# A change to a kernel

A Trainium2 kernel in Tile for eight cores. Each change is traced through the code before it is run; then its result is given, and at the end why.

## The inputs

From the reference program:

~~~python
kernel_name = 'mk_vit_tower_d1_tok_img1024_r4_4554fd'
~~~

The reference program's inputs, by name, type and shape, before any split over the cores:

~~~text
x: bfloat16 [16, 5, 128, 128]
L0_tok_W: bfloat16 [320, 256]
L0_tok_gamma: bfloat16 [256]
L0_attn_Wq: bfloat16 [256, 1024]
L0_attn_Wk: bfloat16 [256, 1024]
L0_attn_Wv: bfloat16 [256, 1024]
L0_attn_Wg: bfloat16 [256, 1024]
L0_attn_Wa: bfloat16 [256, 16]
L0_attn_ba: bfloat16 [16]
L0_attn_Wo: bfloat16 [1024, 256]
L0_attn_gn_w: bfloat16 [1024]
L0_attn_gn_b: bfloat16 [1024]
L0_ffn_w_router: bfloat16 [256, 8]
L0_ffn_w1: bfloat16 [8, 256, 1024]
L0_ffn_b1: bfloat16 [8, 1024]
L0_ffn_w2: bfloat16 [8, 1024, 256]
L0_ffn_b2: bfloat16 [8, 256]
~~~

## The kernel

This version passes the check below.

~~~python
import contextlib
import ml_dtypes
import numpy as np
from concourse import bass, mybir
from concourse.libnrt import PhysicalAddress, get_dma_mask_from_physical, logical_to_physical_core_id
AF = mybir.ActivationFunctionType
ALU = mybir.AluOpType
BF = mybir.dt.bfloat16
F32 = mybir.dt.float32
ALL = (mybir.EngineType.PE, mybir.EngineType.Activation, mybir.EngineType.DVE, mybir.EngineType.Pool, mybir.EngineType.SP)
C = 96
def input_shard_spec():
    return {"x": (("core_a", "core_b", "hbm"), None, None, None)}
def kernel(tc, ins, outs):
    nc = tc.nc
    full = lambda a: a[tuple(slice(None) for _ in a.shape)]
    ins = {k: full(a) for k, a in ins.items()}
    out = full(outs[0])
    x = ins["x"]
    ii = np.arange(128)
    ident_np = np.eye(128, dtype=np.float32)
    bones_np = np.kron(np.eye(2, dtype=np.float32), np.full((64, 64), 1.0 / 128, np.float32))
    icol_np = (1 + ii[:, None]).astype(np.float32)
    mask_np = np.where(ii[:, None] > ii[None, :], np.float32(-1e30), np.float32(0.0))
    tri_np = (ii[:, None] <= ii[None, :]).astype(np.float32)
    iota_np = np.broadcast_to(1 + ii[None, :], (128, 128)).astype(np.float32)
    cf_d = nc.inline_tensor(np.concatenate([ident_np, bones_np, icol_np, np.tile(np.kron(np.eye(8), np.ones((8, 1))), (2, 1))], axis=1).astype(np.float32), name="cst_f")
    cb_d = nc.inline_tensor(
        np.concatenate([ident_np, mask_np, mask_np, tri_np, iota_np, np.ones((128, 128), np.float32), np.roll(ident_np, 64, axis=1)], axis=1).astype(ml_dtypes.bfloat16),
        name="cst_b",
    )
    with (
        tc.manual_schedule(engines={mybir.EngineType.PE, mybir.EngineType.Activation, mybir.EngineType.DVE, mybir.EngineType.Pool, mybir.EngineType.SP}),
        tc.sbuf_pool(name="const", bufs=1) as cp,
        tc.sbuf_pool(name="wts", bufs=1) as wp,
        tc.sbuf_pool(name="act", bufs=1) as ap,
        tc.sbuf_pool(name="work", bufs=3) as wk,
        tc.tile_pool(name="dram", bufs=2, space=bass.MemoryType.DRAM) as dp,
        tc.psum_pool(name="psA", bufs=3) as psA,
        tc.psum_pool(name="psC", bufs=1) as psC,
        contextlib.ExitStack() as late,
    ):
        psB_cm = tc.psum_pool(name="psB", bufs=2)
        psB = psB_cm.__enter__()
        pd = {}
        def switch_psum():
            psB_cm.__exit__(None, None, None)
            pd["D"] = late.enter_context(tc.psum_pool(name="psD", bufs=2, reuse_waits="tile"))
        xt = ap.tile([80, 2, 2048], BF, name="xt", tag="th")
        wt = wp.tile([80, 4, 256], BF, name="wt")
        cb = cp.tile([128, 896], BF, name="cb")
        cf = cp.tile([128, 265], F32, name="cf")
        gam = cp.tile([128, 256], BF, name="gam")
        warm = cp.tile([128, 512], BF, name="warm")
        nc.vector.memset(warm[:], 0.0)
        engs = [nc.sync, nc.scalar]
        wsrc = ins["L0_tok_W"].rearrange("(ci j) d -> ci j d", j=8)
        def load_x(b, c, g, eng):
            src = x[b, c].rearrange("(hp i) w -> i hp w", i=8)
            dst = xt[g * 40 + c * 8 : g * 40 + c * 8 + 8, b].rearrange("p (hp w) -> p hp w", w=128)
            eng.dma_start(out=dst[:, :, 0 : 128 - g], in_=src[:, :, g:128])
        nc.gpsimd.dma_start(out=gam[:], in_=ins["L0_tok_gamma"].unsqueeze(0).to_broadcast([128, 256]))
        for g in range(2):
            nc.gpsimd.dma_start(out=wt[g * 40 : g * 40 + 40], in_=wsrc[:, g::2, :])
        for b in range(2):
            for c in range(5):
                for g in range(2):
                    load_x(b, c, g, nc.gpsimd if b == 1 and c == 4 else (nc.sync, nc.scalar)[g])
        nc.scalar.dma_start(out=cb[:], in_=cb_d[:, :])
        wa = wp.tile([128, 2, 32], BF, name="wa")
        nc.vector.memset(wa[:], 0.0)
        wa_n = wp.tile([128, 2, 16], BF, name="wa_n")
        ba_p = cp.tile([1, 32], BF, name="ba_p")
        nc.vector.memset(ba_p[:], 0.0)
        ba_n = cp.tile([1, 16], BF, name="ba_n")
        nc.gpsimd.dma_start(out=wa_n[:], in_=ins["L0_attn_Wa"].rearrange("(k p) n -> p k n", p=128))
        nc.gpsimd.dma_start(out=ba_n[:], in_=ins["L0_attn_ba"].unsqueeze(0))
        for par in range(2):
            nc.gpsimd.tensor_copy(wa[:, :, 8 * par : 8 * par + 8], wa_n[:, :, par::2])
            nc.gpsimd.tensor_copy(ba_p[:, 8 * par : 8 * par + 8], ba_n[:, par::2])
        nc.gpsimd.dma_start(out=cf[:], in_=cf_d[:, :])
        vec = cp.tile([80, 128], BF, name="vec")
        nc.gpsimd.dma_start(out=vec[0:64, :], in_=ins["L0_ffn_b1"].rearrange("e (m p) -> (e m) p", p=128))
        nc.gpsimd.dma_start(out=vec[64:72, :], in_=ins["L0_attn_gn_w"].rearrange("(m p) -> m p", p=128))
        nc.gpsimd.dma_start(out=vec[72:80, :], in_=ins["L0_attn_gn_b"].rearrange("(m p) -> m p", p=128))
        wr_b = cp.tile([128, 2, 8], BF, name="wr_b")
        nc.gpsimd.dma_start(out=wr_b[:], in_=ins["L0_ffn_w_router"].rearrange("(k p) n -> p k n", p=128))
        b2_b = cp.tile([8, 256], BF, name="b2_b")
        nc.gpsimd.dma_start(out=b2_b[:], in_=ins["L0_ffn_b2"][:, :])
        wq = {}
        for nm in ("Wq", "Wk", "Wv", "Wg"):
            wq[nm] = wp.tile([128, 2, 1024], BF, name="w_" + nm)
            nc.sync.dma_start(out=wq[nm][:], in_=ins["L0_attn_" + nm].rearrange("(k p) n -> p k n", p=128))
        wo = wp.tile([128, 8, 256], BF, name="wo")
        w1 = wp.tile([128, 8, 2, 1024], BF, name="w1")
        w2 = wp.tile([128, 8, 8, 256], BF, name="w2")
        def load_late():
            nc.sync.dma_start(out=wo[:], in_=ins["L0_attn_Wo"].rearrange("(m p) n -> p m n", p=128))
            for e in range(8):
                nc.sync.dma_start(out=w1[:, e], in_=ins["L0_ffn_w1"][e].rearrange("(k p) n -> p k n", p=128))
                nc.sync.dma_start(out=w2[:, e], in_=ins["L0_ffn_w2"][e].rearrange("(m p) n -> p m n", p=128))
        identf, bones, icol, hmask = cf[:, 0:128], cf[:, 128:256], cf[:, 256:257], cf[:, 257:265]
        identb, maskb, tri = cb[:, 0:128], cb[:, 128:384].rearrange("p (a c) -> p a c", a=2), cb[:, 384:512]
        iota, onesb, rollb = cb[:, 512 : 512 + C], cb[:, 640:768], cb[:, 768:896]
        nhalf = cp.tile([128, 8], F32, name="nhalf")
        nc.gpsimd.memset(nhalf[:], -0.5)
        LR = ap.tile([128, 2, 2, 256], BF, name="LR")
        pc6 = ap.tile([64, 8, 2, 256], BF, name="pc6", tag="D1")
        nc.vector.memset(pc6[:, 0:6], 1.0)
        nc.vector.memset(pc6[:, 6:8], 0.0)
        for a_ in range(2):
            nc.vector.memset(pc6[:, 6 + a_, 0, 128 * a_ + 64 : 128 * a_ + 128], -1e30)
            nc.vector.memset(pc6[:, 6 + a_, 1, 128 * a_ : 128 * a_ + 64], 1.0)
        ones = cp.tile([64, 256], F32, name="ones")
        nc.vector.memset(ones[:], 1.0)
        gnw = cp.tile([128, 2, 8], F32, name="gnw")
        b1f = cp.tile([128, 8, 8], F32, name="b1f")
        wrf = cp.tile([128, 2, 8], F32, name="wrf")
        def prep_vec():
            vps = psA.tile([128, 80], BF, name="vps", tag="ps")
            nc.tensor.transpose(vps[:], vec[:], identb[0:80, 0:80])
            nc.vector.tensor_copy(b1f[:].rearrange("p e m -> p (e m)"), vps[:, 0:64])
            nc.vector.tensor_scalar_mul(gnw[:].rearrange("p a m -> p (a m)"), vps[:, 64:80], 0.5)
        h = ap.tile([128, 4, 256], F32, name="h")
        xnT = ap.tile([128, 2, 512], BF, name="xnT")
        qk = ap.tile([128, 8, 2, 512], BF, name="qk")
        v = ap.tile([128, 4, 1024], BF, name="v")
        th = ap.tile([128, 8, 512], BF, name="th")
        oT = ap.tile([128, 8, 512], BF, name="oT", tag="oT")
        D = {0: ap.tile([128, 16, 384], BF, name="D0", tag="D0")}
        def rstd(dst, var):
            nc.gpsimd.tensor_tensor(dst, var, nhalf[:, 0:1], ALU.pow)
        def center_router():
            cps = psA.tile([128, 8], F32, name="cps", tag="ps")
            for k in range(2):
                nc.tensor.matmul(cps[:], onesb, wr_b[:, k, :], start=(k == 0), stop=(k == 1))
            for k in range(2):
                nc.vector.scalar_tensor_tensor(wrf[:, k, :], cps[:], -1.0 / 256, wr_b[:, k, :], ALU.mult, ALU.add)
        def act_table(fn):
            d_ = wk.tile([128, 1], F32, name="dummy", bufs=1)
            nc.scalar.activation(d_[:], warm[:, 0:1], fn)
        def warm_pe(n, late=False):
            wps = psC.tile([128, 512], F32, name="wmp", tag="acc")
            for _ in range(n):
                nc.tensor.matmul(wps[:], warm[:, 0:128], warm[:], start=True, stop=True)
        emb = {}
        def embed_mm(b):
            e2_ps = psB.tile([128, 2, 512], F32, name="e_ps", tag="psb")
            for i in range(2):
                for s in range(4):
                    nc.tensor.matmul(e2_ps[:, i, 0:256], xt[:, b, i * 1024 + 2 * s : i * 1024 + 2 * s + 1017 : 8], wt[:, s, :], start=(s == 0), stop=(s == 3))
            emb[b] = e2_ps
        def embed_st(b):
            st = wk.tile([128, 2, 6], F32, name="st", bufs=2)
            for i in range(2):
                nc.vector.bn_stats(st[:, i], emb[b][:, i, 0:256])
            emb[b] = emb[b], st
        def embed_front(b):
            e2_ps, st = emb[b]
            mv = wk.tile([128, 2, 2], F32, name="mv", bufs=2)
            ve = wk.tile([128, 2], F32, name="ve", bufs=2)
            us = []
            for i in range(2):
                nc.vector.bn_aggr(mv[:, i], st[:, i])
            for i in range(2):
                u = wk.tile([128, 256], F32, name="u", tag="u", bufs=4)
                us.append(u)
                nc.vector.scalar_tensor_tensor(u[:], e2_ps[:, i, 0:256], mv[:, i, 0:1], gam[:], ALU.subtract, ALU.mult)
            nc.vector.tensor_scalar_add(ve[:], mv[:, :, 1], 1e-5)
            st2 = wk.tile([128, 2, 6], F32, name="st2", bufs=2)
            mv2 = wk.tile([128, 2, 2], F32, name="mv2", bufs=2)
            w_ = wk.tile([128, 2], F32, name="w_", bufs=2)
            for i in range(2):
                nc.vector.bn_stats(st2[:, i], us[i][:])
            for i in range(2):
                nc.vector.bn_aggr(mv2[:, i], st2[:, i])
            nc.vector.scalar_tensor_tensor(w_[:], ve[:], 1e-5, mv2[:, :, 1], ALU.mult, ALU.add)
            r1 = wk.tile([128, 2], F32, name="r1", bufs=2)
            s2 = wk.tile([128, 2], F32, name="s2", bufs=2)
            nc.gpsimd.tensor_tensor(s2[:], w_[:], nhalf[:, 0:2], ALU.pow)
            nc.gpsimd.tensor_tensor(r1[:], ve[:], nhalf[:, 0:2], ALU.pow)
            emb[b] = us, mv2, s2, r1
        def embed_back(b):
            us, mv2, s2, r1 = emb[b]
            xns = []
            for i in range(2):
                xn = wk.tile([128, 256], BF, name="xn")
                xns.append(xn)
                nc.vector.tensor_scalar(xn[:], us[i][:], mv2[:, i, 0:1], s2[:, i : i + 1], ALU.subtract, ALU.mult)
            x_ps = psA.tile([128, 2, 2, 128], BF, name="x_ps", tag="ps")
            for i in range(2):
                for k in range(2):
                    nc.tensor.transpose(x_ps[:, k, i, :], xns[i][:, k * 128 : k * 128 + 128], identb)
            (nc.scalar.copy if b == 0 else nc.vector.tensor_copy)(xnT[:, :, b * 256 : b * 256 + 256], x_ps[:].rearrange("p k i c -> p k (i c)"))
            for i in range(2):
                nc.gpsimd.tensor_scalar_mul(h[:, 2 * b + i, :], us[i][:], r1[:, i : i + 1])
        scr = dp.tile([2, 16, 8, 2, 256], BF, name="scr")
        def decay_prep(b):
            q = slice(32 * b, 32 * b + 32)
            a_ps = psA.tile([64, 256], F32, name="a_ps", tag="ps")
            for k in range(2):
                nc.tensor.matmul(a_ps[q], wa[:, k, :], xnT[:, k, b * 256 : b * 256 + 256], start=(k == 0), stop=False)
            nc.tensor.matmul(a_ps[q], ba_p[:], cb[0:1, 640:768].unsqueeze(1).to_broadcast([1, 2, 128]), start=False, stop=True)
            sp = wk.tile([64, 256], F32, name="sp", bufs=1)
            nc.scalar.activation(sp[q], a_ps[q], AF.Softplus)
            return sp
        def decay_chain(b, sp):
            q = slice(32 * b, 32 * b + 32)
            cum = wk.tile([64, 256], F32, name="cum", bufs=1)
            nc.vector.tensor_tensor_scan(cum[q], ones[q], sp[q], 0.0, ALU.mult, ALU.add)
            res = wk.tile([64, 256], F32, name="res", tag="sp", bufs=1)
            eng = nc.vector if b == 0 else nc.gpsimd
            eng.tensor_copy(pc6[q, 0, 0], cum[q])
            eng.tensor_tensor(res[q], cum[q], pc6[q, 0, 0], ALU.subtract)
            eng.tensor_copy(pc6[q, 1, 0], res[q])
            eng.tensor_tensor(res[q], res[q], pc6[q, 1, 0], ALU.subtract)
            eng.tensor_copy(pc6[q, 2, 0], res[q])
            if b == 0:
                decay_fin(b)
        def decay_fin(b):
            q = slice(32 * b, 32 * b + 32)
            nc.vector.tensor_scalar_mul(pc6[q, 3:6, 1], pc6[q, 0:3, 0], -1.0)
            nc.sync.dma_start(out=scr[b], in_=pc6[32 * b : 32 * b + 16])
            nc.sync.dma_start(out=LR[:, b].rearrange("p l x -> p (l x)"), in_=scr[b].rearrange("h k l x -> (h k) (l x)"))
        Lh = {}
        def l_build(b, i, eng):
            Lh[b, i] = wk.tile([128, 256], BF, name="Lh", bufs=8)
            eng.tensor_scalar_mul(Lh[b, i][:], LR[:, b, 0, :], hmask[:, i : i + 1])
        def qk_mm(b, mp):
            bs = slice(b * 256, b * 256 + 256)
            p = psB.tile([128, 2, 512], F32, name="qk_ps", tag="psb")
            for j in range(2):
                m = 2 * mp + j
                for i, nm in enumerate(("Wq", "Wk")):
                    for k in range(2):
                        nc.tensor.matmul(p[:, j, i * 256 : i * 256 + 256], wq[nm][:, k, m * 128 : m * 128 + 128], xnT[:, k, bs], start=(k == 0), stop=(k == 1))
            nc.scalar.activation(qk[:, 2 * mp : 2 * mp + 2, :, bs], p[:].rearrange("p j (i x) -> p j i x", i=2), AF.Silu)
        def qk1_mm(m, tag="ps"):
            p = (psA if tag == "ps" else pd["D"]).tile([128, 512], F32, name="qk1_ps", tag=tag)
            for i, nm in enumerate(("Wq", "Wk")):
                for k in range(2):
                    nc.tensor.matmul(p[:, i * 256 : i * 256 + 256], wq[nm][:, k, m * 128 : m * 128 + 128], xnT[:, k, 256:512], start=(k == 0), stop=(k == 1))
            tq = wk.tile([128, 512], F32, name="tq", bufs=2)
            nc.scalar.activation(tq[:], p[:], AF.Tanh, scale=0.5)
            qk1[m] = p, tq
        qk1 = {}
        def qk1_st(m):
            p, tq = qk1[m]
            nc.vector.scalar_tensor_tensor(qk[:, m, :, 256:512], tq[:].rearrange("p (i x) -> p i x", i=2), 1.0, p[:].rearrange("p (i x) -> p i x", i=2), ALU.add, ALU.mult)
        def v_mm(t, hf, eng=None, tag="ps"):
            p = (psA if tag == "ps" else pd["D"]).tile([128, 512], F32, name="v_ps", tag=tag)
            for k in range(2):
                nc.tensor.matmul(p[:], xnT[:, k, t * 128 : t * 128 + 128], wq["Wv"][:, k, hf * 512 : hf * 512 + 512], start=(k == 0), stop=(k == 1))
            (nc.scalar.copy if eng else nc.vector.tensor_copy)(v[:, t, hf * 512 : hf * 512 + 512], p[:])
        def g_mm(b, m, tag="ps"):
            bs = slice(b * 256, b * 256 + 256)
            p = (psA if tag == "ps" else pd["D"]).tile([128, 512], F32, name="g_ps", tag=tag)
            for k in range(2):
                nc.tensor.matmul(p[:, 0:256], wq["Wg"][:, k, m * 128 : m * 128 + 128], xnT[:, k, bs], start=(k == 0), stop=(k == 1))
            nc.scalar.activation(th[:, m, bs], p[:, 0:256], AF.Tanh, scale=0.5)
        def d_pair(b, i):
            if b not in D:
                D[b] = ap.tile([128, 16, 384], BF, name="D1", tag="D1")
            dps = [psA.tile([128, 512], F32, name="dps", tag="ps") for _ in range(2)]
            for g in range(2):
                for j in range(2):
                    q = slice(64 * j, 64 * j + 64)
                    dg = dps[j][:].rearrange("p (a c) -> p a c", c=256)[:, :, 64 * (j ^ g) : 64 * (j ^ g) + 64]
                    nc.tensor.matmul(dg, (rollb if g else identb)[q, :], maskb[q, :, q], start=(g == 0), stop=False, skip_group_check=True)
            Lt, Rt = Lh[b, i], LR[:, b, 1]
            for a in range(2):
                for j in range(2):
                    q = slice(64 * j, 64 * j + 64)
                    nc.tensor.matmul(dps[j][:, 256 * a : 256 * a + 256 - 128 * a], Lt[q, 128 * a : 128 * a + 128], Rt[q, 128 * a : 256], start=False, stop=a == 1, skip_group_check=True)
            for j in range(2):
                nc.scalar.activation(D[b][:, 2 * i + j, :], dps[j][:, 0:384], AF.Exp)
        ost = {}
        As, Sp = {}, {}
        def att_s0(b, m):
            bs = slice(b * 256, b * 256 + 256)
            if m == 0:
                ost[b] = wk.tile([128, 8, 6], F32, name="ost", bufs=2)
            if b == 0:
                sps2 = psB.tile([128, 2, 512], F32, name="sps", tag="psb")
                sps = [sps2[:, 0], sps2[:, 1], sps2]
            else:
                sps = [pd["D"].tile([128, 512], F32, name="sps1", tag="pse") for _ in range(2)]
            for hh in range(2):
                ps_ = slice(64 * hh, 64 * hh + 64)
                q_ = qk[ps_, m, 0, bs]
                k_ = qk[ps_, m, 1, bs]
                nc.tensor.matmul(sps[hh][:, 0:256], k_[:, 0:128], q_, start=True, stop=True)
                nc.tensor.matmul(sps[hh][:, 256:384], k_[:, 128:256], q_[:, 128:256], start=True, stop=True)
            As[b, m] = sps
        def att_s(b, m):
            att_s0(b, m)
            att_a(b, m)
        def att_a(b, m, hs=(0, 1)):
            if 0 in hs:
                Sp[b, m] = As[b, m]
                As[b, m] = wk.tile([128, 2, 384], BF, name="A", bufs=4)
            sps, A = Sp[b, m], As[b, m]
            if b == 0:
                nc.vector.tensor_tensor(A[:], sps[2][:, :, 0:384], D[b][:, 2 * m : 2 * m + 2, :], ALU.mult)
            else:
                for hh in hs:
                    nc.vector.tensor_tensor(A[:, hh], sps[hh][:, 0:384], D[b][:, 2 * m + hh, :], ALU.mult)
        def att_o(b, m, st=True):
            bs = slice(b * 256, b * 256 + 256)
            A = As[b, m]
            ops = (psC if b == 0 else psA).tile([128, 512], F32, name="ops", tag="acc" if b == 0 else "ps")
            for hh in range(2):
                hd = 2 * m + hh
                po = slice(64 * hh, 64 * hh + 64)
                nc.tensor.matmul(ops[po, 0:256], v[:, 2 * b, hd * 64 : hd * 64 + 64], A[:, hh, 0:256], start=True, stop=False, skip_group_check=True)
                nc.tensor.matmul(ops[po, 128:256], v[:, 2 * b + 1, hd * 64 : hd * 64 + 64], A[:, hh, 256:384], start=False, stop=True, skip_group_check=True)
            nc.scalar.copy(oT[:, m, bs], ops[:, 0:256])
            if st:
                att_t(b, m)
        def att_t(b, m):
            nc.vector.bn_stats(ost[b][:, m, :], oT[:, m, b * 256 : b * 256 + 256])
        gn_st = {}
        def gn_a(b, g):
            bs = slice(b * 256, b * 256 + 256)
            ms = slice(4 * g, 4 * g + 4)
            o3 = ost[b][:, ms].rearrange("p m (e s) -> p e m s", s=3)
            Y = wk.tile([128, 2, 4, 2], F32, name="Y", bufs=2)
            nc.vector.tensor_copy(Y[:, :, :, 0], o3[:, :, :, 1])
            msq = wk.tile([128, 2, 4], F32, name="msq", bufs=2)
            nc.vector.tensor_tensor(msq[:], o3[:, :, :, 1], o3[:, :, :, 1], ALU.mult)
            nc.vector.scalar_tensor_tensor(Y[:, :, :, 1], o3[:, :, :, 2], 1.0 / 128, msq[:], ALU.mult, ALU.add)
            gn_st[b, g] = Y
        def gn_b(b, g):
            Y = gn_st[b, g]
            gps = psA.tile([128, 4, 2], F32, name="gps", tag="ps")
            for e in range(2):
                nc.tensor.matmul(gps[:].rearrange("p m s -> p (m s)"), bones, Y[:, e].rearrange("p m s -> p (m s)"), start=(e == 0), stop=(e == 1))
            gn_st[b, g] = gps
        def gn_b2(b, g):
            gps = gn_st[b, g]
            gm = wk.tile([128, 4, 2], F32, name="gm", bufs=2)
            nc.vector.tensor_copy(gm[:], gps[:])
            gv = wk.tile([128, 4], F32, name="gv", bufs=2)
            nc.vector.tensor_tensor(gv[:], gm[:, :, 0], gm[:, :, 0], ALU.mult)
            nc.vector.scalar_tensor_tensor(gv[:], gm[:, :, 1], 1e-5 if b == 0 else 16e-5, gv[:], ALU.add, ALU.subtract)
            gr = wk.tile([128, 4], F32, name="gr", bufs=2)
            nc.gpsimd.tensor_tensor(gr[:], gv[:], nhalf[:, 0:4], ALU.pow)
            mg = wk.tile([128, 4], F32, name="mg", bufs=2)
            nc.vector.tensor_tensor(mg[:], gm[:, :, 0], gnw[:, 0, 4 * g : 4 * g + 4], ALU.mult)
            gn_st[b, g] = mg, gr
        def gn_c(b, g):
            ms = slice(4 * g, 4 * g + 4)
            mg, gr = gn_st[b, g]
            gs = wk.tile([128, 4], F32, name="gs", bufs=2)
            nc.vector.tensor_tensor(gs[:], gr[:], gnw[:, 0, ms], ALU.mult)
            gb = wk.tile([128, 4], F32, name="gb", bufs=2)
            nc.vector.tensor_tensor(gb[:], gr[:], mg[:], ALU.mult)
            nc.vector.tensor_tensor(gb[:], gnw[:, 1, ms], gb[:], ALU.subtract)
            gn_st[b, g] = gs, gb
        def gn_m(b, g, i, act=False):
            bs = slice(b * 256, b * 256 + 256)
            gs, gb = gn_st[b, g]
            m = 4 * g + i
            on = wk.tile([128, 256], BF, name="on")
            if act:
                nc.scalar.activation(on[:], oT[:, m, bs], AF.Identity, bias=gb[:, i : i + 1], scale=gs[:, i : i + 1])
            else:
                nc.vector.tensor_scalar(on[:], oT[:, m, bs], gs[:, i : i + 1], gb[:, i : i + 1], ALU.mult, ALU.add)
            ons[b, m] = on
        def gn_g(b, g, i):
            bs = slice(b * 256, b * 256 + 256)
            m = 4 * g + i
            nc.vector.scalar_tensor_tensor(oT[:, m, bs], th[:, m, bs], 1.0, ons[b, m][:], ALU.add, ALU.mult)
        ons = {}
        def gn_ms(b, g, r, acts=()):
            for i in r:
                gn_m(b, g, i, i in acts)
                if i - 1 in r:
                    gn_g(b, g, i - 1)
            gn_g(b, g, r[-1])
        x2 = ap.tile([128, 4, 256], BF, name="x2")
        wgt = ap.tile([128, 4, 8], BF, name="wgt")
        sel = ap.tile([128, 4, 8], BF, name="sel")
        pm = ap.tile([128, 4, 8], F32, name="pm")
        pmb = ap.tile([128, 4, 8], BF, name="pmb")
        rt = {}
        def router_wo(b, g):
            if g == 0:
                rt[b] = pd["D"].tile([128, 2, 256], F32, name="wo_ps", tag="psd" if b == 0 else "pse")
            p = rt[b]
            for m in range(4 * g, 4 * g + 4):
                for i in range(2):
                    t = 2 * b + i
                    nc.tensor.matmul(p[:, i], oT[:, m, t * 128 : t * 128 + 128], wo[:, m, :], start=(m == 0 and i == 0), stop=(m == 7), skip_group_check=True)
        rr = {}
        def r_a0(b):
            p = rt[b]
            for i in range(2):
                t = 2 * b + i
                nc.vector.tensor_tensor(h[:, t, :], p[:, i], h[:, t, :], ALU.add)
        def r_a(b):
            st = wk.tile([128, 2, 6], F32, name="st", bufs=2)
            xp = (psA if b else pd["D"]).tile([128, 2, 2, 128], F32, name="xp", tag="ps" if b else "psd")
            for i in range(2):
                for k in range(2):
                    nc.tensor.transpose(xp[:, i, k, :], h[:, 2 * b + i, k * 128 : k * 128 + 128], identf)
            mv = wk.tile([128, 2, 2], F32, name="mv", bufs=2)
            ve = wk.tile([128, 2], F32, name="ve", bufs=2)
            xTt = wk.tile([128, 2, 2, 128], F32, name="xTt", bufs=1)
            xT0, xT1 = xTt[:, 0], xTt[:, 1]
            for i in range(2):
                nc.vector.bn_stats(st[:, i], h[:, 2 * b + i, :])
            for i in range(2):
                nc.vector.bn_aggr(mv[:, i], st[:, i])
            nc.vector.tensor_copy(xTt[:], xp[:])
            nc.vector.tensor_scalar_add(ve[:], mv[:, :, 1], 1e-5)
            r1 = wk.tile([128, 2], F32, name="r1", bufs=2)
            nc.gpsimd.tensor_tensor(r1[:], ve[:], nhalf[:, 0:2], ALU.pow)
            rr[b] = mv, r1, (xT0, xT1)
        def r_b(b):
            mv, r1, xTf = rr[b]
            lp = (psA if b else pd["D"]).tile([128, 2, 8], F32, name="lp", tag="ps" if b else "psd")
            for i in range(2):
                for k in range(2):
                    nc.tensor.matmul(lp[:, i], xTf[i][:, k, :], wrf[:, k, :], start=(k == 0), stop=(k == 1))
            rr[b] = mv, r1, lp
        def r_c(b):
            mv, r1, lp = rr[b]
            ts = slice(2 * b, 2 * b + 2)
            lg = lp
            mx = wk.tile([128, 2, 8], F32, name="mx", bufs=1)
            for i in range(2):
                nc.vector.max(mx[:, i], lg[:, i])
            dd = wk.tile([128, 2, 8], F32, name="dd", bufs=1)
            nc.vector.tensor_tensor(dd[:], lg[:], mx[:, :, 0:1].to_broadcast([128, 2, 8]), ALU.subtract)
            nc.vector.memset(mx[:, :, 2:8], 3e38)
            rep = wk.tile([128, 2, 8], F32, name="rep", bufs=1)
            for i in range(2):
                nc.vector.match_replace(rep[:, i], mx[:, i], lg[:, i], 3.2e38)
            nc.vector.tensor_tensor(sel[:, ts, :], rep[:], lg[:], ALU.not_equal)
            nmr = wk.tile([128, 2], F32, name="nmr", bufs=1)
            nc.vector.scalar_tensor_tensor(nmr[:], mv[:, :, 0], -1.0, r1[:], ALU.mult, ALU.mult)
            nc.scalar.activation(x2[:, 2 * b, :], h[:, 2 * b, :], AF.Identity, bias=nmr[:, 0:1], scale=r1[:, 0:1])
            nc.gpsimd.tensor_scalar(x2[:, 2 * b + 1, :], h[:, 2 * b + 1, :], mv[:, 1, 0:1], r1[:, 1:2], ALU.subtract, ALU.mult)
            nc.vector.tensor_tensor(dd[:], dd[:], r1[:].unsqueeze(2).to_broadcast([128, 2, 8]), ALU.mult)
            tt = wk.tile([128, 2, 8], F32, name="tt", bufs=1)
            nc.scalar.activation(tt[:], dd[:], AF.Tanh, scale=0.5)
            rt[b] = tt
        def r_d(b):
            ts = slice(2 * b, 2 * b + 2)
            pp = (psA if b else psC).tile([128, 2, 8], F32, name="pp", tag="ps" if b else "acc")
            nc.tensor.matmul(pp[:, 0], tri, sel[:, 2 * b, :], start=True, stop=True)
            nc.tensor.matmul(pp[:, 1], tri, sel[:, 2 * b + 1, :], start=True, stop=False)
            nc.tensor.matmul(pp[:, 1], onesb, sel[:, 2 * b, :], start=False, stop=True)
            nc.vector.tensor_tensor(pm[:, ts, :], pp[:], sel[:, ts, :], ALU.mult)
            rr[b] = pp
            Pm = ap.tile([128, 16 * C + 2048], BF, name="P", tag=f"D{b}")
            P[b] = Pm[:, 0 : 16 * C].rearrange("p (t e c) -> p t e c", t=2, e=8)
            PB[b] = Pm[:, 16 * C :].rearrange("p (e x) -> p e x", e=8)
            ex_p(b, 0, nc.vector)
            for e in range(1, 8):
                ex_p(b, e, nc.vector if e == 1 else nc.gpsimd)
            nc.vector.tensor_copy(pmb[:, ts, :], pm[:, ts, :])
            nc.vector.tensor_reduce(cmax[:, b : b + 1], rr[b][:, 1], mybir.AxisListType.X, ALU.max)
            if b == 1:
                nc.vector.tensor_scalar(flag[:], cmax[:, 0:1], cmax[:, 1:2], float(C), ALU.max, ALU.is_gt)
        def pos_rows(b):
            tp = psA.tile([8, 2, 128], BF, name="tp", tag="ps")
            for tt in range(2):
                nc.tensor.transpose(tp[:, tt], pmb[:, 2 * b + tt, :], identb)
            pT = wk.tile([8, 256], BF, name="pT", bufs=1)
            nc.vector.tensor_copy(pT[:], tp[:].rearrange("p t x -> p (t x)"))
            sc = dp.tile([1, 2048], BF, name="sc")
            nc.sync.dma_start(out=sc[0].rearrange("(e x) -> e x", e=8), in_=pT[:])
            nc.sync.dma_start(out=PB[b].rearrange("p e x -> p (e x)"), in_=sc[:].to_broadcast([128, 2048]))
        def router_weights(b):
            ts = slice(2 * b, 2 * b + 2)
            tt = rt[b]
            dn = wk.tile([128, 2, 8], F32, name="dn", bufs=1)
            nc.vector.tensor_scalar(dn[:], tt[:], -1.0, 1.0, ALU.mult, ALU.add)
            nc.vector.reciprocal(dn[:], dn[:])
            ex = wk.tile([128, 2, 8], F32, name="ex", bufs=1)
            se = wk.tile([128, 2], F32, name="se", bufs=1)
            nc.vector.scalar_tensor_tensor(ex[:], tt[:], 1.0, dn[:], ALU.add, ALU.mult)
            nc.vector.tensor_reduce(se[:], ex[:], mybir.AxisListType.X, ALU.add)
            nc.vector.reciprocal(se[:], se[:])
            nc.vector.tensor_tensor(ex[:], ex[:], sel[:, ts, :], ALU.mult)
            nc.vector.tensor_tensor(wgt[:, ts, :], ex[:], se[:].unsqueeze(2).to_broadcast([128, 2, 8]), ALU.mult)
        P, PT, PB, acc, wTs = {}, {}, {}, {}, {}
        cmax = cp.tile([128, 2], F32, name="cmax")
        flag = cp.tile([128, 1], mybir.dt.int32, name="flag")
        def overflow(tag):
            pt = lambda shape, dt: pd["D"].tile(shape, dt, name="ovp", tag=tag)
            fv = nc.values_load(flag[127:128, 0:1], engines=ALL, min_val=0, max_val=1)
            with tc.If(fv > 0, label="ov"):
                xT2 = ap.tile([128, 2, 512], BF, name="xT2", tag="oT")
                for t in range(4):
                    xps = pt([128, 2, 128], BF)
                    for k in range(2):
                        nc.tensor.transpose(xps[:, k], x2[:, t, k * 128 : k * 128 + 128], identb)
                    nc.vector.tensor_copy(xT2[:, :, t * 128 : t * 128 + 128], xps[:])
                wov = wk.tile([128, 4, 8], F32, name="wov", bufs=1)
                nc.vector.scalar_tensor_tensor(wov[:], pm[:], float(C), wgt[:], ALU.is_gt, ALU.mult)
                hD = ap.tile([128, 8, 512], BF, name="hD", tag="th")
                with tc.For_i(0, 8, 1) as e:
                    for m in range(8):
                        hps = pt([128, 512], F32)
                        for k in range(2):
                            nc.tensor.matmul(hps[:], w1[:, bass.ds(e, 1), k, m * 128 : m * 128 + 128].rearrange("p a n -> p (a n)"), xT2[:, k, :], start=(k == 0), stop=(k == 1))
                        nc.scalar.activation(hD[:, m, :], hps[:], AF.Gelu_apprx_tanh, bias=b1f[:, bass.ds(e, 1), m])
                    for t in range(4):
                        yps = pt([128, 256], F32)
                        for m in range(8):
                            nc.tensor.matmul(yps[:], hD[:, m, t * 128 : t * 128 + 128], w2[:, bass.ds(e, 1), m, :].rearrange("p a n -> p (a n)"), start=(m == 0), stop=(m == 7))
                        nc.vector.scalar_tensor_tensor(h[:, t, :], yps[:], wov[:, t, bass.ds(e, 1)], h[:, t, :], ALU.mult, ALU.add)
        def dispatch(b):
            acc[b] = psC.tile([128, 512], F32, name="acc", tag="acc")[:].rearrange("p (t d) -> p t d", t=2)
            wps = psA.tile([8, 2, 128], BF, name="wps", tag="ps")
            for tt in range(2):
                nc.tensor.transpose(wps[:, tt], wgt[:, 2 * b + tt, :], identb)
            wT = wk.tile([8, 2, 128], BF, name="wT", bufs=2)
            nc.vector.tensor_copy(wT[:], wps[:])
            wTs[b] = wT
        def dispatch2(b):
            wT = wTs[b]
            for tt in range(2):
                nc.tensor.matmul(acc[b][:, tt], wT[:, tt], b2_b[:], start=(tt == 0), stop=False, skip_group_check=True)
        def ex_p(b, e, eng):
            for tt in range(2):
                t = 2 * b + tt
                eng.tensor_scalar(P[b][:, tt, e, :], iota, pm[:, t, e : e + 1], None, ALU.is_equal)
        xg, hT = {}, {}
        def ex_pt(b, e2):
            PT[b, e2] = wk.tile([C, 2, 256], BF, name="PT", bufs=2)
            nc.vector.tensor_scalar(PT[b, e2][:], PB[b][0:C, 2 * e2 : 2 * e2 + 2, :], icol[0:C], None, ALU.is_equal)
        def ex_gather(b, e, act=False):
            gp = psA.tile([128, 2, C], F32, name="gp", tag="ps")
            for k in range(2):
                for tt in range(2):
                    nc.tensor.matmul(gp[:, k], x2[:, 2 * b + tt, k * 128 : k * 128 + 128], P[b][:, tt, e, :], start=(tt == 0), stop=(tt == 1))
            xg[b, e] = wk.tile([128, 2, C], BF, name="xg")
            (nc.scalar.copy if act else nc.vector.tensor_copy)(xg[b, e][:], gp[:])
        def ex_w1(b, e, hf):
            hp = pd["D"].tile([128, 4, 128], F32, name="hp", tag="pse" if b == 1 and e % 2 else "psd")
            if hf == 0:
                hT[b, e] = wk.tile([128, 8, C], BF, name="hT")
            for m in range(4):
                for k in range(2):
                    c0 = (4 * hf + m) * 128
                    nc.tensor.matmul(hp[:, m, 0:C], w1[:, e, k, c0 : c0 + 128], xg[b, e][:, k], start=(k == 0), stop=(k == 1))
            for m in range(4):
                nc.scalar.activation(hT[b, e][:, 4 * hf + m, :], hp[:, m, 0:C], AF.Gelu_apprx_tanh, bias=b1f[:, e, 4 * hf + m : 4 * hf + m + 1])
        ys = {}
        def ex_w2(b, e):
            yp = psA.tile([C, 512], F32, name="yp", tag="ps")
            for m in range(8):
                nc.tensor.matmul(yp[:, 0:256], hT[b, e][:, m, :], w2[:, e, m, :], start=(m == 0), stop=(m == 7))
            for tt in range(2):
                nc.tensor.matmul(yp[:, 256:257], P[b][:, tt, e, :], wgt[:, 2 * b + tt, e : e + 1], start=(tt == 0), stop=(tt == 1))
            ys[b, e] = wk.tile([C, 256], BF, name="y")
            nc.vector.tensor_scalar(ys[b, e][:], yp[:, 0:256], yp[:, 256:257], None, ALU.mult)
        def ex_scatter(b, e):
            for tt in range(2):
                nc.tensor.matmul(acc[b][:, tt], PT[b, e // 2][:, e % 2, tt * 128 : tt * 128 + 128], ys[b, e][:], start=False, stop=(e == 7), skip_group_check=True)
        def expert_step(b, i, hook=lambda s: None):
            if i < 8:
                if i < 7 and (b, i) != (0, 0):
                    ex_gather(b, i + 1, b == 0 and i < 4)
                ex_w1(b, i, 0)
                if (b, i) == (0, 0):
                    ex_gather(b, 1, True)
                hook(0)
                ex_w1(b, i, 1)
            if 1 <= i < 8 and i % 2 == 1 and (b, i) != (1, 1):
                ex_pt(b, i // 2)
            if (b, i) == (1, 2):
                dispatch2(b)
            if i >= 2 and (b, i) != (1, 8):
                ex_scatter(b, i - 2)
            hook(1)
            if b == 1 and i == 0:
                router_weights(b)
            if 1 <= i <= 8:
                ex_w2(b, i - 1)
            if (b, i) == (1, 8):
                ex_scatter(b, i - 2)
            if b == 1 and i == 1:
                dispatch(b)
                ex_pt(b, 0)
            hook(2)
        ov = out.rearrange("b s d -> (b s) d").rearrange("(r t p) d -> p r t d", r=8, p=128)
        def finish(b):
            mine = [ap.tile([128, 256], BF, name=f"mine{b}{tt}") for tt in range(2)]
            ev = ap.tile([128, 2, 8, 256], BF, name=f"every{b}", tag="qk" if b == 0 else "v")
            every = [ev[:, 0], ev[:, 1]]
            if b == 1:
                nc.gpsimd.memset(ev[:], 0.0)
            for tt in range(2):
                if b == 0:
                    nc.gpsimd.tensor_copy(mine[tt][:], h[:, tt, :])
                else:
                    nc.vector.tensor_tensor(mine[tt][:], acc[b][:, tt], h[:, 2 * b + tt, :], ALU.add)
            if b == 0:
                with tc.collective(replica_groups=[list(range(8))], shared_outs=[ev[:]], sems=2) as cc:
                    for tt in range(2):
                        cc.remote_dma_broadcast_einops(every[tt], mine[tt][:], remote_sem=cc.sems[tt], repeat="R p f -> S p R f")
                    for tt in range(2):
                        cc.wait_inc(cc.sems[tt], 16, acquire=[every[tt]])
            else:
                pieces = [(tt, slice(64 * q, 64 * q + 64)) for tt in range(2) for q in range(2)]
                with tc.collective(replica_groups=[list(range(8))], shared_outs=[ev[:]], sems=4) as cc:
                    for arm in tc.SwitchCoreId([mybir.EngineType.Pool]):
                        lg = arm.logical % 128
                        near = [logical_to_physical_core_id(lg - lg % 8 + q, arm.pa.node_id, trn_type="TRN2") for q in range(8)]
                        pa = PhysicalAddress.from_phys(near[0])
                        mask = get_dma_mask_from_physical(arm.pa.phys, near[0])
                        arrivals = sum(bin(get_dma_mask_from_physical(q, near[0])).count("1") for q in near)
                        for n, (tt, ps) in enumerate(pieces):
                            cc.remote_dma(every[tt][ps, lg % 8], mine[tt][ps], remote_sem=cc.sems[n], pid=pa.pnc, routing_id=arm.pa.rid, dma_engine_mask=mask)
                        if lg % 8 == 0:
                            for n, (tt, ps) in enumerate(pieces):
                                cc.wait_inc(cc.sems[n], arrivals, acquire=[every[tt][ps]])
                for n, (tt, ps) in enumerate(pieces):
                    (nc.scalar if n % 2 == 0 else nc.sync).dma_start(out=ov[ps, :, 2 * b + tt], in_=every[tt][ps])
                return
            for tt in range(2):
                nc.sync.dma_start(out=ov[:, :, 2 * b + tt], in_=every[tt])
        act_table(AF.Softplus)
        warm_pe(11)
        embed_mm(0)
        embed_st(0)
        warm_pe(5)
        embed_mm(1)
        embed_front(0)
        warm_pe(4)
        embed_back(0)
        embed_st(1)
        embed_front(1)
        warm_pe(2)
        sp0 = decay_prep(0)
        qk_mm(0, 0)
        qk_mm(0, 1)
        decay_chain(0, sp0)
        qk_mm(0, 2)
        embed_back(1)
        qk_mm(0, 3)
        center_router()
        prep_vec()
        qk_mm(1, 0)
        for hf in range(2):
            v_mm(0, hf)
        sp1 = decay_prep(1)
        for hf in range(2):
            v_mm(1, hf)
        act_table(AF.Exp)
        decay_chain(1, sp1)
        for m in range(4):
            g_mm(0, m)
        for i in range(6):
            l_build(0, i, nc.vector)
        for i in range(10):
            if i < 8:
                d_pair(0, i)
            if i < 2:
                l_build(0, i + 6, nc.vector)
                warm_pe(2)
            if i == 2:
                decay_fin(1)
                load_late()
            if 2 <= i < 6:
                g_mm(0, i + 2)
            if 3 <= i < 8:
                l_build(1, i - 3, nc.gpsimd)
            if i == 7:
                gn_b(0, 0)
                gn_b2(0, 0)
            if 1 <= i < 9:
                att_s(0, i - 1)
            if i == 8:
                d_pair(1, 0)
            if i >= 2:
                att_o(0, i - 2)
            if i == 5:
                gn_a(0, 0)
        switch_psum()
        v_mm(2, 0, 1, "pse")
        d_pair(1, 1)
        warm_pe(2)
        gn_c(0, 0)
        gn_a(0, 1)
        gn_b(0, 1)
        gn_m(0, 0, 0)
        gn_b2(0, 1)
        for i in range(5, 8):
            l_build(1, i, nc.gpsimd)
        gn_m(0, 0, 1)
        for i in range(2):
            gn_g(0, 0, i)
        for i in range(2, 4):
            gn_m(0, 0, i)
        for i in range(2, 4):
            gn_g(0, 0, i)
        v_mm(3, 0, 1, "pse")
        warm_pe(1)
        d_pair(1, 2)
        router_wo(0, 0)
        gn_c(0, 1)
        gn_ms(0, 1, range(0, 4), (1, 3))
        qk1_mm(2, "pse")
        d_pair(1, 3)
        warm_pe(1)
        router_wo(0, 1)
        qk1_st(2)
        d_pair(1, 4)
        v_mm(2, 1, 1, "pse")
        r_a0(0)
        r_a(0)
        d_pair(1, 5)
        v_mm(3, 1, 1, "pse")
        d_pair(1, 6)
        r_b(0)
        d_pair(1, 7)
        act_table(AF.Gelu_apprx_tanh)
        warm_pe(2)
        r_c(0)
        r_d(0)
        att_s0(1, 0)
        warm_pe(2)
        ex_gather(0, 0)
        pos_rows(0)
        warm_pe(1)
        att_a(1, 0)
        router_weights(0)
        gpos = [(0, 2), (1, 2), (2, 1), (2, 2), (3, 1), (3, 2), (4, 0), (4, 1)]
        def hook0(i):
            def f(s):
                n = 2 * i + s
                if s < 2:
                    if 0 < n < 9:
                        att_o(1, n - 1, False)
                    if n < 7:
                        att_s(1, n + 1)
                    if 1 < n < 10:
                        att_t(1, n - 2)
                if (i, s) == (0, 2):
                    dispatch(0)
                if (i, s) == (1, 2):
                    dispatch2(0)
                if s < 2 and n < 5:
                    qk1_mm(n + 3)
                    qk1_st(n + 3)
                if (i, s) in gpos:
                    g_mm(1, gpos.index((i, s)))
                if (i, s) == (2, 2):
                    gn_a(1, 0)
                if (i, s) == (3, 0):
                    gn_b(1, 0)
                    gn_b2(1, 0)
                if (i, s) == (3, 2):
                    gn_c(1, 0)
                    gn_ms(1, 0, range(0, 2))
                if (i, s) == (4, 0):
                    gn_ms(1, 0, range(2, 4))
                if (i, s) == (4, 1):
                    gn_a(1, 1)
                if (i, s) == (4, 2):
                    router_wo(1, 0)
                if (i, s) == (4, 2):
                    gn_b(1, 1)
                    gn_b2(1, 1)
                if (i, s) == (5, 0):
                    gn_c(1, 1)
                    gn_ms(1, 1, range(0, 2))
                if (i, s) == (5, 2):
                    gn_ms(1, 1, range(2, 4))
                if (i, s) == (6, 1):
                    router_wo(1, 1)
                if (i, s) == (6, 2):
                    r_a0(1)
                    r_a(1)
                if (i, s) == (7, 0):
                    r_b(1)
                if (i, s) == (7, 0):
                    r_c(1)
                if (i, s) == (7, 1):
                    r_d(1)
                if (i, s) == (7, 2):
                    pos_rows(1)
            return f
        for i in range(8):
            expert_step(0, i, hook0(i))
        ex_gather(1, 0)
        expert_step(0, 8)
        expert_step(1, 0)
        expert_step(0, 9)
        nc.vector.tensor_tensor(h[:, 0:2, :], acc[0], h[:, 0:2, :], ALU.add)
        for i in range(1, 10):
            expert_step(1, i, lambda s: overflow('pse') if (i, s) == (2, 0) else None)
            if i == 2:
                finish(0)
        finish(1)
~~~

## The check

Each version is built for the chip and then run in the instruction-level simulator with its race detector on. The run must end, and the outputs must be finite and agree with the reference within bounds. A version can fail by a data race, a semaphore race, a deadlock, NaN or inf, wrong values, a read of memory that it has not written, or a refusal by the build. The simulator fills memory that was never written with NaN and refuses most reads of bytes that still belong to an earlier tile. Tile gives a tile its slot at its first write; tiles of one tag take their slots in the order in which the code first writes them, while other ready work may be reordered; a deadlock over slots is found when the kernel is built.

## Change 1, to the kernel above

~~~diff
--- before.py
+++ after.py
@@ -140,7 +140,7 @@
             d_ = wk.tile([128, 1], F32, name="dummy", bufs=1)
             nc.scalar.activation(d_[:], warm[:, 0:1], fn)
         def warm_pe(n, late=False):
-            wps = psC.tile([128, 512], F32, name="wmp", tag="acc")
+            wps = (psA if late else psC).tile([128, 512], F32, name="wmp", tag="ps" if late else "acc")
             for _ in range(n):
                 nc.tensor.matmul(wps[:], warm[:, 0:128], warm[:], start=True, stop=True)
         emb = {}
@@ -408,11 +408,14 @@
             ve = wk.tile([128, 2], F32, name="ve", bufs=2)
             xTt = wk.tile([128, 2, 2, 128], F32, name="xTt", bufs=1)
             xT0, xT1 = xTt[:, 0], xTt[:, 1]
+            if b:
+                nc.vector.tensor_copy(xTt[:], xp[:])
             for i in range(2):
                 nc.vector.bn_stats(st[:, i], h[:, 2 * b + i, :])
+            if b == 0:
+                nc.vector.tensor_copy(xTt[:], xp[:])
             for i in range(2):
                 nc.vector.bn_aggr(mv[:, i], st[:, i])
-            nc.vector.tensor_copy(xTt[:], xp[:])
             nc.vector.tensor_scalar_add(ve[:], mv[:, :, 1], 1e-5)
             r1 = wk.tile([128, 2], F32, name="r1", bufs=2)
             nc.gpsimd.tensor_tensor(r1[:], ve[:], nhalf[:, 0:2], ALU.pow)
@@ -667,8 +670,6 @@
             if i == 2:
                 decay_fin(1)
                 load_late()
-            if 2 <= i < 6:
-                g_mm(0, i + 2)
             if 3 <= i < 8:
                 l_build(1, i - 3, nc.gpsimd)
             if i == 7:
@@ -679,38 +680,42 @@
             if i == 8:
                 d_pair(1, 0)
             if i >= 2:
-                att_o(0, i - 2)
+                att_o(0, i - 2, i < 9)
             if i == 5:
                 gn_a(0, 0)
+            if i == 8:
+                warm_pe(2, True)
+        gn_c(0, 0)
+        gn_m(0, 0, 0)
+        att_t(0, 7)
         switch_psum()
+        g_mm(0, 4, "pse")
+        g_mm(0, 5, "pse")
+        d_pair(1, 1)
+        gn_a(0, 1)
+        gn_m(0, 0, 1)
         v_mm(2, 0, 1, "pse")
-        d_pair(1, 1)
-        warm_pe(2)
-        gn_c(0, 0)
-        gn_a(0, 1)
         gn_b(0, 1)
-        gn_m(0, 0, 0)
         gn_b2(0, 1)
         for i in range(5, 8):
             l_build(1, i, nc.gpsimd)
-        gn_m(0, 0, 1)
+        warm_pe(1)
         for i in range(2):
             gn_g(0, 0, i)
         for i in range(2, 4):
             gn_m(0, 0, i)
         for i in range(2, 4):
             gn_g(0, 0, i)
-        v_mm(3, 0, 1, "pse")
-        warm_pe(1)
         d_pair(1, 2)
+        g_mm(0, 6, "pse")
+        g_mm(0, 7, "pse")
         router_wo(0, 0)
         gn_c(0, 1)
         gn_ms(0, 1, range(0, 4), (1, 3))
-        qk1_mm(2, "pse")
+        v_mm(3, 0, 1, "pse")
         d_pair(1, 3)
         warm_pe(1)
         router_wo(0, 1)
-        qk1_st(2)
         d_pair(1, 4)
         v_mm(2, 1, 1, "pse")
         r_a0(0)
@@ -720,15 +725,16 @@
         d_pair(1, 6)
         r_b(0)
         d_pair(1, 7)
+        qk1_mm(2, "pse")
+        warm_pe(1)
+        r_c(0)
         act_table(AF.Gelu_apprx_tanh)
-        warm_pe(2)
-        r_c(0)
         r_d(0)
+        qk1_st(2)
+        warm_pe(1, True)
         att_s0(1, 0)
-        warm_pe(2)
         ex_gather(0, 0)
         pos_rows(0)
-        warm_pe(1)
         att_a(1, 0)
         router_weights(0)
         gpos = [(0, 2), (1, 2), (2, 1), (2, 2), (3, 1), (3, 2), (4, 0), (4, 1)]
@@ -770,13 +776,12 @@
                     gn_b2(1, 1)
                 if (i, s) == (5, 0):
                     gn_c(1, 1)
-                    gn_ms(1, 1, range(0, 2))
                 if (i, s) == (5, 2):
-                    gn_ms(1, 1, range(2, 4))
+                    gn_ms(1, 1, range(0, 4))
                 if (i, s) == (6, 1):
                     router_wo(1, 1)
+                    r_a0(1)
                 if (i, s) == (6, 2):
-                    r_a0(1)
                     r_a(1)
                 if (i, s) == (7, 0):
                     r_b(1)
~~~

### Trace

1. Hunks in order.
   - `warm_pe`: with `late` true, the tile comes from psA tag "ps" instead of psC tag "acc".
   - `r_a`: the copy of `xp` into `xTt` runs before `bn_stats` for b=1, and between `bn_stats` and `bn_aggr` for b=0.
   - Main loop: `g_mm(0, 4..7)` is removed; `att_o(0, 7)` skips its statistics; `warm_pe(2, True)` is added at i=8.
   - After the loop: `gn_c(0,0)`, `gn_m(0,0,0)` and `att_t(0,7)` precede `switch_psum()`. Four `g_mm` calls on "pse" are spread behind it, and `v_mm(2,0)`, `v_mm(3,0)`, `gn_a(0,1)` and some warm-ups move.
   - Router part: `qk1_mm(2)` goes behind `d_pair(1,7)`; `qk1_st(2)` behind `r_d(0)`; the Gelu `act_table` behind `r_c(0)`; one late warm-up precedes `att_s0(1,0)`.
   - `hook0`: `gn_ms(1,1)` becomes one call of four at (5,2), and `r_a0(1)` moves to (6,1).

2. PSUM total. psA has 3 banks, psC 1, and psB 2 tiles of 2 banks, which makes 8. After the switch, psD has two tags of 2 banks, again 8. The new calls use existing tags, and no tile exceeds [128,512] F32, or 2 KiB. The bank count stays at 8.

3. Late warm-up at i=8. psA order there is dps, dps of `d_pair(0,7)` and `gps` at i=7, then two dps of `d_pair(1,0)` and the warm tile. Can the warm tile starve? It needs one of the three slots, such as that of `gps`, which `gn_b2(0,0)` releases through `nc.vector.tensor_copy(gm[:], gps[:])`. That DVE instruction is written at i=7 and needs only the matmuls of `gn_b(0,0)`. The warm tile has no reader, so its release depends on PE alone. `d_pair(1,1)` then needs two free slots, such as those of the two dps of `d_pair(1,0)`; their `AF.Exp` reads are already queued on ACT. No circular wait appears.

4. Statistics of m=7. `att_o(0, i - 2, i < 9)` gives st true for m=0..6 (i=2..8) and false for m=7 (i=9). Does `gn_a(0,1)` read `ost[0][:,4:8]` with column 7 unwritten? `att_t(0, 7)` stands before `switch_psum()`, and `gn_a(0, 1)` follows `d_pair(1, 1)`. `att_t(0,7)` reads `oT[:,7,0:256]`, written by the ACT copy inside `att_o(0,7)`. All eight columns are filled before the read.

5. Early `gn_c(0,0)` and `gn_m(0,0,0)`. `gn_st[0,0]` holds `(mg, gr)` since `gn_b2(0,0)` at i=7. `gn_c` turns it into `(gs, gb)` once; the old call is deleted. `gn_m` runs for i=0, 1, then `gn_g` 0, 1, then `gn_m` 2, 3, then `gn_g` 2, 3: at most two live "on" tiles against three slots. `gs` and `gb` have two buffers, for (0,0) and (0,1). In-place `gn_g` on `oT` columns 0..3 comes after `gn_a(0,0)`, whose statistics were taken earlier. The name and slot lifetimes hold.

6. Gate producer. Which values of `th` may now be read early? `gn_g(0,0,·)` reads m=0..3, written by `for m in range(4): g_mm(0, m)` before the loop. `gn_g(0,1,·)` reads m=4..7. Calls 4 and 5 stand right after `switch_psum()`, and 6 and 7 after `d_pair(1, 2)`; `gn_ms(0, 1, range(0, 4), (1, 3))` follows both. All four removed calls are thus replaced ahead of their reader. Only `p[:, 0:256]` of the PSUM tile is written, and only that is read.

7. First use of psD. `g_mm(0,4,"pse")` now replaces `v_mm` as the first writer over psB's banks. The last psB tenants are `sps` of `att_s(0,6)` and `att_s(0,7)`, read by `att_a` on DVE at i=7 and i=8. DVE work before those reads needs nothing issued after the switch, and the pool carries `reuse_waits="tile"`. The wait can be met.

8. "pse" ring of two slots: g4, g5, v(2,0), g6, g7, v(3,0), v(2,1), v(3,1), qk1(2), then sps1 twice. For the first eight, the reader is one ACT instruction issued in the same call: g4's Tanh frees v(2,0)'s slot, g5's frees g6's, v(2,0)'s copy frees g7's. ACT is strict FIFO by the Trainium skill's TensorE page. Its intervening work is Exp of `d_pair` and Identity of `gn_m`. Those Identity instructions need `gn_c(0,1)` on DVE, fed by `gn_b(0,1)` on PE before g6. No wait points forward.

9. qk1(2) is held until the DVE instruction of `qk1_st(2)`. `att_s0(1,0)` needs both "pse" slots, so PE stops there until DVE passes `r_c`, `r_d` and `qk1_st(2)`. What does DVE need from PE on that way? The `lp` matmuls of `r_b(0)`, the `pp` matmuls of `r_d(0)`, and qk1's own matmuls, all written before `att_s0(1,0)`. `qk1_st` also needs Tanh into `tq`, which precedes `r_c`'s ACT work. `att_s0(1,0)` reads `qk` m=0, written by `qk_mm(1,0)`, so moving m=2 costs it nothing; m=2 is first read by `att_s(1,2)` at n=1. The chain closes forward.

10. psC "acc". `pp` of `r_d(0)` takes it after `warm_pe(1)` and keeps it until `tensor_reduce(cmax...)`. The later warm-up is on psA, and `dispatch(0)` takes acc at (0,2), after that reduce. psA for the late warm-up needs a dps slot, freed by Exp.

11. Activation table. `r_c(0)` uses Identity and Tanh, now before the Gelu dummy; `r_d` has no ACT instruction. The dummy only reads `warm[:, 0:1]`, so values do not depend on its place.

12. `r_a`. For b=1 DVE waits at the copy for four transposes of `h`. These need `r_a0(1)`, now at (6,1), and a psA slot. Earlier psA tiles are `gp` and `yp`, whose DVE reads precede. `xTt` is written before `r_b`'s matmuls in either branch; `st` is filled before `bn_aggr`.

13. `r_a0(1)` follows `router_wo(1,1)`, whose m=7 matmuls carry `stop=(m == 7)`; the sum is complete. `gn_ms(1,1,range(0,4))` at (5,2) follows `gn_c(1,1)` at (5,0). The order m0, m1, g0, m2, g1, m3, g2, g3 fits three "on" slots. `th` for m=4..7 is written by (4,1), the last `gpos` entry, and `router_wo(1,1)` at (6,1) reads afterwards.

14. Weighing. Every moved producer still stands before its reader, and no slot waits on later work. The riskiest access is the pair of `sps1` tiles taking both "pse" slots while qk1(2) is unread; `qk1_st(2)` before `att_s0(1, 0)` closes it. Next is `ost` column 7, closed by `att_t(0, 7)`. The forecast is a pass, with residual doubt about the pool handover at `switch_psum()`.

Verdict before the run: it passes the check (chance of passing: 91 in 100).

### Result

The version passed the check.

## Why change 1 passed

A near version deadlocked:

~~~text
concourse.bass_interp.DeadlockException: Deadlock detected!
Tile sps1_1026 (needed by I-1029, InstMatmult from kernel.py::292) is waiting for a slot of tag 'pse' of pool 'psD' (bufs=2); all of that tag's slots are held by qk1_ps_970, sps1_1025.
If the tiles on a line above must be live at the same time, raise bufs= for their tag or give some of them another tag.
Core 0, ins I-1030, InstMatmult from kernel.py::293 deadlocked waiting for instruction I-1029, InstMatmult from kernel.py::292 to start in instruction I-1030
Core 0, ins I-1032, InstMatmult from kernel.py::543 deadlocked waiting for instruction I-1030, InstMatmult from kernel.py::293 to start in instruction I-1032
[cut]
~~~

From that version to this one:

~~~diff
--- before.py
+++ after.py
@@ -731,9 +731,9 @@
         act_table(AF.Gelu_apprx_tanh)
         r_d(0)
+        qk1_st(2)
         warm_pe(1, True)
         att_s0(1, 0)
         ex_gather(0, 0)
         pos_rows(0)
-        qk1_st(2)
         att_a(1, 0)
         router_weights(0)
~~~

The place most likely to break is `att_s0(1, 0)`. It takes two `sps1` tiles of tag "pse", which has two slots, while `qk1_ps` of `qk1_mm(2, "pse")` is live until `qk1_st(2)` reads it on DVE. The first `sps1` reuses the slot freed by `v_mm(3, 1, 1, "pse")`; the second needs that of `qk1_ps`. Here `qk1_st(2)` stands before `att_s0(1, 0)`. The DVE work ahead of it in `r_c(0)` and `r_d(0)` needs only PE results issued earlier, so the slot comes free.

The near version had `qk1_st(2)` behind `ex_gather(0, 0)` and `pos_rows(0)`. Its message names tag 'pse' held by `qk1_ps_970` and `sps1_1025`, with `sps1_1026` waiting in I-1029, and I-1030 and I-1032 stuck behind it. The rest is cut. Likely the cycle closes on DVE: the copies of `gp` and `tp` preceded `qk1_st(2)` there, and they wait for matmuls and transposes that PE issues after `att_s0(1, 0)`.

The rule under `tc.manual_schedule`, when no other slot of the tag can come free, is that a slot's releasing reader must not be queued behind work that needs the waiting tile's engine to advance past the instruction that waits. The slot half comes from the message, the queue order from the code; the Trainium skill calls VectorE's queue strict FIFO. The kernel before the change had `qk1_st(2)` right after `router_wo(0, 1)`.

The trace in hindsight. The forecast was right. Step 9 decided it, and step 14 named the same pair of tiles and the line that closes it. Step 9 found that the DVE work up to `qk1_st(2)` needs only PE work "all written before `att_s0(1,0)`", which the code confirms.

Step 2 is false in "no tile exceeds [128,512] F32, or 2 KiB": psB's `e_ps`, `qk_ps` and `sps` are [128, 2, 512] F32, 4 KiB, as its own count of two banks each implies. The total of 8 banks stands.

Step 13 is loose where it sets `router_wo(1,1)` as what reads after `th` is written: the reader of `th` is `gn_g`, inside `gn_ms` at (5, 2), and `router_wo(1, 1)` reads the `oT` that `gn_g` writes. Both come after (4, 1), so the order holds.

Step 7 rests on the unprinted meaning of `reuse_waits="tile"`. The pass settles the doubt over `switch_psum()` in the simulator; the handover on a chip is not run.

To carry over. When a PSUM tile's reader is moved later, check whether a later tile of the same tag needs its slot, and whether anything ahead of that reader on its engine waits for PE work queued behind the tile that is waiting.
